# A change to a kernel

A Trainium2 kernel in raw Bass. Each change is traced through the code before it is run; then its result is given, and at the end why.

## The inputs

From the reference program:

~~~python
kernel_name = 'mk_hybrid_d1_jaxref_r8_9e6b59'
~~~

The reference program's inputs, by name, type and shape:

~~~text
L0_attn_a_x: float32 [8, 256, 256]
L0_attn_a_w_qkv: float32 [256, 768]
L0_attn_a_w_out: float32 [256, 256]
L0_attn_a_q_gain: float32 [16]
L0_attn_b_key: float32 [2, 256, 256]
L0_attn_b_value: float32 [2, 256, 256]
L0_attn_b_Wqkv: float32 [768, 256]
L0_attn_b_Wproj: float32 [256, 256]
L0_attn_b_bproj: float32 [256]
L0_ffn_router_w: float32 [256, 64]
L0_ffn_router_bias: float32 [64]
L0_ffn_wg: float32 [64, 256, 64]
L0_ffn_wu: float32 [64, 256, 64]
L0_ffn_wd: float32 [64, 64, 256]
L0_ffn_swg: float32 [2, 256, 256]
L0_ffn_swu: float32 [2, 256, 256]
L0_ffn_swd: float32 [2, 256, 256]
~~~

## The kernel

This version passes the check below. Parts that the changes do not touch are left out, as marked.

~~~python
from contextlib import ExitStack
import numpy as np
import concourse.bass as bass
from concourse import mybir
F32 = mybir.dt.float32
BF16 = mybir.dt.bfloat16
I32 = mybir.dt.int32
U32 = mybir.dt.uint32
ALU = mybir.AluOpType
ACT = mybir.ActivationFunctionType
AX = mybir.AxisListType
P = 128
B, S, D = 8, 256, 256
NT = B * S // P
TB = S // P
GT = 4
GROUPS = NT // GT
KC = D // P
H, HD = 16, 16
VW = 32
E, FF, K = 64, 64, 4
SH = 512
SC = SH // P
# ... lines 24 to 36 left out
        self.sem, self.per_run = sem, per_run
# ... lines 38 to 40 left out
def pipeline(eng, items, depth, unroll, step):
    first = 2 * depth
    loops = (items - first) // unroll
    flags = lambda s: [0 <= s - d < items for d in range(depth + 1)]
    for s in range(first):
        step(s, s % unroll, flags(s))
    with eng.Fori(0, loops) as i:
        for j in range(unroll):
            step(i * unroll + (first + j), (first + j) % unroll, [True] * (depth + 1))
    for s in range(first + loops * unroll, items + depth):
        step(s, s % unroll, flags(s))
def build(nc, t):
    with ExitStack() as ctx:
        def sb(name, shape, dt=F32):
            return ctx.enter_context(nc.sbuf_tensor(name, shape, dt))
        def signal(name, per_run=0):
            return Signal(ctx.enter_context(nc.semaphore(name)), per_run)
        X = sb("X", [P, NT, D])
        stats = sb("stats", [P, NT, 6])
        mv = sb("mv", [P, NT, 2])
        ve = sb("ve", [P, NT])
        rstd = sb("rstd", [P, NT])
# ... lines 63 to 69 left out
        ident = sb("ident", [P, P])
        cb = sb("cb", [P, 5 * P], BF16)
        identb, mask_s, mask_t, ltri, onesb = (cb[:, i * P:(i + 1) * P] for i in range(5))
# ... lines 73 to 77 left out
        headsel = sb("headsel", [P, 2 * KC, P])
        cs = sb("cs", [P, 2, S])
        gain = sb("gain", [P, KC])
        wqk = [sb(f"wqk{r}", [P, KC, 2 * D]) for r in range(2)]
        wv = [sb(f"wv{r}", [P, KC, D]) for r in range(2)]
        wo = [sb(f"wo{r}", [P, KC, D]) for r in range(2)]
        bproj = sb("bproj", [P, D])
        rw = sb("rw", [P, KC, E])
        rb = sb("rb", [P, E])
        iot = sb("iot", [P, E])
        iotb = sb("iotb", [P, E], BF16)
        jcol = sb("jcol", [P, 1])
        swg = sb("swg", [P, KC, SH])
# ... lines 91 to 101 stand in the diff
        xnt_all = big[:, NT * D:].rearrange("p (c n) -> p c n", c=KC)
        y_all = big[:, NT * D:].rearrange("p (i d) -> p i d", i=NT)
        arena = sb("arena", [P, 12288])
# ... lines 105 to 113 left out
        gring = [big[:, NT * D + D * i:NT * D + D * (i + 1)] for i in range(GRING)]
        tmp = sb("tmp", [P, 8800])
# ... lines 116 to 132 left out
        nmx = [tmp[:, 128 + 4 * i:132 + 4 * i] for i in range(2)]
# ... lines 134 to 137 left out
        pairk = tmp[:, 3840:4096].bitcast(BF16).rearrange("p (a n) -> p a n", a=GT)
        msum = tmp[:, 256:320].bitcast(BF16)
        gk = tmp[:, 184:192]
        gs = tmp[:, 192:194]
        gr = tmp[:, 194:196]
        ex = tmp[:, 2304:2304 + NT * E].rearrange("p (i e) -> p i e", i=NT)
        prod = tmp[:, 512:1536]
        msk = [tmp[:, 3584 + 128 * i:3712 + 128 * i].bitcast(BF16) for i in range(2)]
        cum = [tmp[:, 1600:1632].bitcast(BF16), tmp[:, 320:352].bitcast(BF16)]
# ... lines 147 to 163 stand in the diff
        xdt = [tmp[:, 5120 + 512 * i:5632 + 512 * i].rearrange("p (c n) -> p c n", c=KC) for i in range(4)]
        eh = [tmp[:, 2048 + 128 * i:2176 + 128 * i] for i in range(4)]
        eth = [tmp[:, 3456 + 128 * i:3584 + 128 * i] for i in range(2)]
        eg = [tmp[:, 3712 + 128 * i:3840 + 128 * i] for i in range(2)]
        zero = sb("zero", [P, D])
        ps = [ctx.enter_context(nc.psum_tensor(f"ps{i}", [P, 512], F32)) for i in range(8)]
# ... lines 170 to 174 left out
        ve_ready, rstd_ready = signal("ve_ready", 2), signal("rstd_ready", 4)
# ... lines 176 to 187 left out
        both_ready = signal("both_ready")
        neg_out, neg_spread = signal("neg_out", 16), signal("neg_spread", 16)
        hot_in, hot_ready = signal("hot_in"), signal("hot_ready", 3)
# ... lines 191 to 203 stand in the diff
        sd_done, sx_added = signal("sd_done", 8), signal("sx_added", 8)
        fixed_in = [signal(f"fixed_in{i}", 80 * FIXED // FRING) for i in range(FRING // GROUP)]
        over_in = [signal(f"over_in{i}", 64 * FIXED // RING) for i in range(RING)]
# ... lines 207 to 211 left out
        g_in = [signal(f"g_in{i}", 16 * NT * K // GRING) for i in range(GRING)]
        g_used = signal("g_used", NT * K)
        bstat_done, baggr_done = signal("bstat_done"), signal("baggr_done")
        bve_ready, brstd_ready, stored = signal("bve_ready"), signal("brstd_ready"), signal("stored")
        FIRST = ("ident", "rotm", "headsum", "headsel", "cs", "gain", "wqk0", "wv0")
        CONSTS = [(cload, "cload"), (ident[:, :], "ident"), (rotm[:, :], "rotm"), (headsum[:, :], "headsum"), (headsel[:, :, :], "headsel"),
# ... lines 218 to 231 left out
        cum0, cum_half, disp = signal("cum0"), signal("cum_half", GROUPS), signal("disp")
        disp_base = [0]
# ... lines 234 to 272 left out
                    sp.dma_start(hot[KR + 8 * part:KR + 8 * part + 8, 8 * half:8 * half + 8], t["ident"][0:8, 0:8]).then_inc(hot_in.sem, 16)
# ... lines 274 to 334 left out
        def _(pool):
            pool.memset(mhalf[:, :], -0.5).then_inc(vpad.sem, 1)
            pool.wait_ge(vpad.sem, 1)
            def rsqrt_variance(run, n):
                pool.wait_ge(*ve_ready(run, n))
                for tiles in (slice(0, TB), slice(TB, NT)):
                    pool.tensor_tensor(rstd[:, tiles], ve[:, tiles], mhalf[:, tiles], ALU.pow).then_inc(rstd_ready.sem, 1)
            for r in range(2):
# ... lines 343 to 369 left out
                def spread_maxima(b, q):
                    pool.wait_ge(*neg_out(r, b * 2 + q + 1))
                    pool.wait_ge(*vb_ready(r, min(b + 2, B)))
                    pool.tensor_copy(qs[b % 3][KR:KM, 8 * q:8 * q + 8, :],
                                     negmax[KR:KM, q:q + 1, :].broadcast_to([KM - KR, 8, S])).then_inc(neg_spread.sem, 1)
                copy_v(0)
                copy_v(1)
                for s in range(B + 1):
# ... lines 378 to 383 left out
                    if s == 0:
                        for i in range(2):
                            pool.wait_ge(*parts_stored[i](r, 128 * B // 2))
# ... lines 387 to 399 stand in the diff
                    for k in range(K):
                        pool.indirect_dma_start(xd[:, :], bass.IndirectOffsetOnAxis(ap=slot[:, i, k:k + 1], axis=0),
                                                xn_all[:, i, :], None).then_inc(scattered.sem, 16)
                def load_rows(s):
# ... lines 404 to 406 left out
                    else:
                        pv = pool.value_load(te[0:1, over_pair(s // 2):over_pair(s // 2) + 1], min_val=0, max_val=EMPTY)
                        pool.dma_start(xpair[i], rows_of(xd, s), cond=(pv & 127) < E).then_inc(xd_in[i].sem, 16)
                def store_over(s):
                    pv = pool.value_load(te[0:1, over_pair(s // 2):over_pair(s // 2) + 1], min_val=0, max_val=EMPTY)
# ... lines 412 to 414 left out
                pool.wait_ge(*te_ready(r, 1))
                pool.wait_ge(*scattered(r, 16 * NT * K))
# ... lines 417 to 445 left out
        def _(pe):
            pe.wait_ge(consts_in.sem, 16 * len(FIRST))
            for r in range(2):
# ... lines 449 to 501 left out
                def scores(b, h):
# ... lines 503 to 506 left out
                    bank = score_bank(n)
                    for tt in range(TB):
                        keys = (tt + 1) * P if causal(r) else S
                        at = tt * P if causal(r) else tt * S
# ... lines 511 to 515 left out
                def probs(b, h):
# ... lines 517 to 522 left out
                    bank = ps[2 + h % 2]
# ... lines 524 to 597 left out
                if r == 1:
                    def turn_tile(b):
                        pe.wait_ge(yt1_ready.sem, max(b - 1, 0))
                        for tt in range(TB):
                            for c in range(KC):
                                mm = pe.transpose(ps[b % 2][:, c * S + tt * P:c * S + tt * P + P],
                                                  y_all[:, b * TB + tt, c * P:(c + 1) * P], ident[:, :])
                        mm.then_inc(yT1_done.sem, 1)
                    def project_tile(b):
                        pe.wait_ge(yt1_ready.sem, b + 1)
                        pe.wait_ge(x1_added.sem, max(b - 1, 0))
                        for tt in range(TB):
                            for c in range(KC):
                                mm = pe.matmul(ps[6 + b % 2][:, tt * D:(tt + 1) * D], ytb[b % 2][:, c * S + tt * P:c * S + tt * P + P],
                                               wo[r][:, c, :], start=(c == 0), stop=(c == KC - 1))
# ... lines 613 to 615 left out
                    for b in range(B):
                        if b + 1 < B:
                            turn_tile(b + 1)
# ... lines 619 to 629 stand in the diff
                    pe.wait_ge(*xnt_ready(r, 2 * g + 2))
                    pe.wait_ge(*lg_read(r, g - 1))
# ... lines 632 to 691 stand in the diff
                    pe.wait_ge(*ext_ready(r, s - 1))
                    for tt in range(2):
                        for c in range(KC):
                            mm = pe.transpose(ps[s % 2][:, c * 2 * P + tt * P:c * 2 * P + tt * P + P],
                                              xpair[s % XRING][:, tt, c * P:(c + 1) * P], ident[:, :])
# ... lines 697 to 735 left out
        def _(act):
            def copy(dst, src):
                return act.activation(dst, src, ACT.Copy)
# ... lines 739 to 743 left out
            for r in range(2):
                barrier(act, "act")
                def project_step(s, i, has):
# ... lines 747 to 763 left out
                    for side in range(2):
                        if has[0]:
# ... lines 766 to 770 left out
                            act.activation(qr[i][:, side * 512:(side + 1) * 512], ps[1 + side][:, :], ACT.Copy,
                                           scale=HD ** -0.5 if r == 1 and side == 0 else 1.0).then_inc(qk_raw.sem, 1)
# ... lines 773 to 786 left out
                def second_part(n, k):
                    act.wait_ge(*res_ready(r, n + 1))
                    copy(pt[k][:, 1, :], res).then_inc(p2_ready.sem, 1)
# ... lines 790 to 793 left out
                def take_turned(b):
                    act.wait_ge(yT_done.sem, b + 1)
                    act.wait_ge(op_done.sem, b)
                    copy(yt, ps[6][:, :]).then_inc(yt_ready.sem, 1)
                def take_maxima(b, q):
                    act.wait_ge(*mT_done(r, b * 2 + q + 1))
                    act.wait_ge(*neg_spread(r, b * 2 + q - 1))
                    copy(negmax[KR:KM, q, :], ps[7][KR:KM, 0:S]).then_inc(neg_out.sem, 1)
                def take_group(b, g):
                    act.wait_ge(*pv_done(r, b * 4 + g + 1))
                    act.wait_ge(*oT_done(r, b * 4 + g - 1))
                    copy(ot[g % 2], ps[4][:, g % 2 * S:g % 2 * S + S]).then_inc(ot_ready.sem, 1)
                def exponent(b, h):
# ... lines 807 to 810 left out
                    act.activation(prob[h % 8][:, 0:n], ps[2 + h % 2][:, 0:n], ACT.Exp).then_inc(exp_ready.sem, 1)
# ... lines 812 to 826 left out
                if r == 1:
                    for b in range(B):
                        act.wait_ge(yT1_done.sem, b + 1)
                        act.wait_ge(op1_done.sem, max(b - 1, 0))
                        copy(ytb[b % 2], ps[b % 2][:, :]).then_inc(yt1_ready.sem, 1)
# ... lines 832 to 860 stand in the diff
                    act.wait_ge(*egu_done(r, j - 3))
                    copy(xdt[j % 4].rearrange("p c n -> p (c n)"), ps[j % 2][:, :]).then_inc(ext_ready.sem, 1)
                def first_results(j):
                    act.wait_ge(*ed_done(r, j + 1))
                    act.wait_ge(*y_out[j % YRING](r, 16 * (j // YRING)))
                    copy(ypair[j % YRING][:, 0, :], down_bank(j, 0)[:, 0:D]).then_inc(ya_ready.sem, 1)
                def tanh_gate(j):
                    act.wait_ge(*egu_done(r, j + 1))
                    act.wait_ge(*eg_ready(r, j - 1))
                    act.activation(eth[j % 2], ps[2 + j % 2][:, 0:P], ACT.Tanh, scale=0.5).then_inc(eth_ready.sem, 1)
# ... lines 871 to 890 left out
        def _(dve):
# ... lines 892 to 894 left out
            for i in range(NT):
                if i % (NT // 4) == 0:
                    dve.wait_ge(x_in[i // (NT // 4)].sem, 16)
                dve.bn_stats(stats[:, i, :], X[:, i, :]).then_inc(stat_b.sem, 1)
            dve.wait_ge(stat_b.sem, NT)
            for i in range(NT):
                dve.bn_aggr(mv[:, i, :], stats[:, i, :]).then_inc(stat_done.sem, 1)
# ... lines 902 to 911 left out
            def normalise(b, done):
                for tt in range(TB):
                    at = bass.ds(b * TB + tt, 1)
# ... lines 915 to 917 left out
            def combine(run, b, i):
                for m in range(TB * K):
# ... lines 920 to 924 left out
                    at = bass.ds(b * TB + tt, 1)
# ... lines 926 to 945 left out
            for r in range(2):
# ... lines 947 to 949 left out
                def project_step(s, i, has):
# ... lines 951 to 974 left out
                    if has[last]:
# ... lines 976 to 981 left out
                        if r == 1:
                            xb = X[:, bass.ds((s - 1) * TB, TB), :]
# ... lines 984 to 1014 left out
                def maximum(b, h):
                    bank = score_bank(b * H + h)
                    dve.wait_ge(*s1_done(r, b * H + h + 1))
                    if causal(r):
                        ins = dve.tensor_reduce(mx[:, :, h], bank[:, 0:3 * P].rearrange("p (a n) -> p a n", a=3), AX.X, ALU.max, negate=True)
                    else:
                        ins = dve.tensor_reduce(mx[:, 0:TB, h], bank[:, :].rearrange("p (t n) -> p t n", t=TB), AX.X, ALU.max, negate=True)
                    ins.then_inc(mx_ready.sem, 1)
                def split_maxima(b, q):
# ... lines 1024 to 1026 left out
                    hi, mid, lo = (mparts[:, q, :, 8 * k:8 * k + 8] for k in range(3))
# ... lines 1028 to 1039 left out
                    dve.tensor_tensor(lo, left, mid, ALU.subtract).then_inc(lo_ready.sem, 1)
                def add_out(s, added, out):
                    b = s - 1
                    xb = X[:, bass.ds(b * TB, TB), :]
                    dve.tensor_tensor(xb, xb, out[:, :].rearrange("p (t d) -> p t d", t=TB), ALU.add).then_inc(added.sem, 1)
                    dve.wait_ge(added.sem, s)
                    settle()
                    for tt in range(TB):
                        dve.bn_stats(stats[:, bass.ds(b * TB + tt, 1), :].rearrange("p a o -> p (a o)"),
                                     X[:, bass.ds(b * TB + tt, 1), :].rearrange("p a d -> p (a d)")).then_inc(stat_a.sem, 1)
# ... lines 1050 to 1065 left out
                if r == 1:
                    dve.wait_ge(bias_added.sem, B)
                    for b in range(B + 1):
                        if b < B:
                            dve.wait_ge(op1_done.sem, b + 1)
                            xb = X[:, b * TB:b * TB + TB, :]
                            dve.tensor_tensor(xb, xb, ps[6 + b % 2][:, :].rearrange("p (t d) -> p t d", t=TB), ALU.add).then_inc(x1_added.sem, 1)
                        if b >= 1:
                            dve.wait_ge(x1_added.sem, b)
                            for i in range((b - 1) * TB, b * TB):
                                dve.bn_stats(stats[:, i, :], X[:, i, :]).then_inc(stat_a.sem, 1)
                barrier(dve, "dve")
                dve.wait_ge(*stat_a(r, 2 * B))
                for i in range(NT):
                    dve.bn_aggr(mv[:, i, :], stats[:, i, :]).then_inc(stat_done.sem, 1)
                stat_at += NT
                dve.wait_ge(stat_done.sem, stat_at)
# ... lines 1083 to 1094 stand in the diff
                    dve.tensor_tensor(lb.rearrange("p (t e) -> p t e", t=GT), lg,
                                      rb[:, :].rearrange("p (a e) -> p a e", a=1).broadcast_to([P, GT, E]), ALU.add).then_inc(topk.sem, 1)
                    dve.wait_ge(*ex_ready(r, g - 1))
                    dve.tensor_reduce(nmx[g % 2], lg, AX.X, ALU.max, negate=True).then_inc(nmx_ready.sem, 1)
                    dve.wait_ge(topk.sem, c0 + 1)
                    for a in range(GT):
                        dve.max(m8[:, 8 * a:8 * a + 8], lb[:, a * E:(a + 1) * E]).then_inc(topk.sem, 1)
                    dve.wait_ge(topk.sem, c0 + 1 + GT)
                    for a in range(GT):
                        dve.max_index(i8[:, 8 * a:8 * a + 8], m8[:, 8 * a:8 * a + 8], lb[:, a * E:(a + 1) * E]).then_inc(topk.sem, 1)
# ... lines 1105 to 1117 stand in the diff
                    dve.wait_ge(*rank_done(r, g - 1))
                    dve.tensor_tensor(m, pairk[:, :, 0:E], pairk[:, :, E:2 * E], ALU.add).then_inc(msk_ready.sem, 1)
                    dve.wait_ge(*msk_ready(r, g + 1))
                    dve.sem_inc(lg_read.sem, 1)
                    dve.tensor_tensor(msum, msk[g % 2][:, 0:2 * E], msk[g % 2][:, 2 * E:4 * E], ALU.add).then_inc(msum_ready.sem, 1)
                    dve.wait_ge(*msum_ready(r, g + 1))
                    dve.tensor_tensor(cumh, cum[g % 2], msum[:, 0:E], ALU.add).then_inc(cum_half.sem, 1)
                    dve.wait_ge(*cum_half(r, g + 1))
                    dve.wait_ge(*rank_done(r, g))
                    dve.tensor_tensor(cum[(g + 1) % 2], cumh, msum[:, E:2 * E], ALU.add).then_inc(cum_ready.sem, 1)
                d = [0]
                def link(ins):
# ... lines 1130 to 1182 stand in the diff
                    dve.wait_ge(gate.sem, c0 + 2)
                    dve.tensor_reduce(gs, gk.rearrange("p (t k) -> p t k", t=TB), AX.X, ALU.add).then_inc(gate.sem, 1)
# ... lines 1185 to 1212 stand in the diff
                    dve.wait_ge(*eth_ready(r, j + 1))
                    dve.scalar_tensor_tensor(out=eg[j % 2], in0=eth[j % 2], scalar=1.0, in1=bank[:, 0:P],
                                             op0=ALU.add, op1=ALU.mult).then_inc(eg_ready.sem, 1)
                    dve.wait_ge(*eg_ready(r, j + 1))
                    dve.wait_ge(*ed_done(r, j - 3))
                    dve.scalar_tensor_tensor(out=eh[j % 4], in0=eg[j % 2], scalar=0.5, in1=bank[:, P:2 * P],
                                             op0=ALU.mult, op1=ALU.mult).then_inc(eh_ready.sem, 1)
                def second_results(j):
                    dve.wait_ge(*ed_done(r, j + 1))
                    dve.wait_ge(*y_out[j % YRING](r, 16 * (j // YRING)))
                    dve.tensor_copy(ypair[j % YRING][:, 1, :], down_bank(j, 1)[:, 0:D]).then_inc(yv_ready.sem, 1)
# ... lines 1224 to 1235 left out
def constants():
# ... lines 1237 to 1245 left out
    half = HD // 2
# ... lines 1247 to 1258 left out
    return dict(cload=cload, ident=eye, rotm=rotm, cs=cs, headsum=headsum, headsel=headsel,
                iot=np.tile(np.arange(E, dtype=np.float32), (P, 1)), jcol=np.arange(P, dtype=np.float32)[:, None])
# ... lines 1261 to 1295 left out
~~~

## The check

Each version is built for the chip and then run in the instruction-level simulator with its race detector on. The run must end, and the outputs must be finite and agree with the reference within bounds. A version can fail by a data race, a semaphore race, a deadlock, NaN or inf, wrong values, a read of memory that it has not written, or a refusal by the build. The simulator fills memory that was never written with NaN and refuses most reads of bytes that still belong to an earlier tile.

## Change 1, to the kernel above

~~~diff
--- before.py
+++ after.py
@@ -91,11 +91,9 @@
         swu = sb("swu", [P, KC, SH])
         swd = sb("swd", [P, SC, D])
         oh = sb("oh", [P, NT, K, E], BF16)
-        rank = sb("rank", [P, NT, E])
         comb = sb("comb", [P, NT, K])
         slot = sb("slot", [P, NT, K], I32)
         te = sb("te", [1, P // 2], I32)
-        eidx = sb("eidx", [P, NT, K])
         big = sb("big", [P, 2 * NT * D])
         v_all = big[:, 0:NT * D].rearrange("p (i h d) -> p i h d", i=NT, h=H)
         xn_all = big[:, 0:NT * D].rearrange("p (i d) -> p i d", i=NT)
@@ -147,17 +145,17 @@
         cumh = tmp[:, 352:384].bitcast(BF16)
         cnt_i = tmp[:, 1664:1728].bitcast(I32)
         ntf = tmp[:, 1728:1792]
-        incl = tmp[:, 1792:1856]
-        base = tmp[:, 1856:1920]
+        tiles = [tmp[:, 1792:1856], tmp[:, 1856:1920]]
         one64 = tmp[:, 1920:1984]
         cmp = tmp[:, 1984:2048]
         tef = tmp[:, 2048:2049]
+        slotf = tmp[:, 2052:2068]
+        owner = tmp[:, 2068:2072]
+        ends = [tmp[:, 2112:2176], tmp[:, 2176:2240]]
         duo = sb("duo", [1, P])[:, :]
-        slotf = tmp[:, 2052:2068]
-        slotmap = tmp[:, 4096:5120]
-        near, ov_i, rk_i = (tmp[:, 2068 + 16 * k:2084 + 16 * k].bitcast(I32) for k in range(3))
-        ov_f, rk_f, far = (tmp[:, 2116 + 16 * k:2132 + 16 * k] for k in range(3))
-        home = tmp[:, 2176:2240]
+        slotmap = tmp[:, 4096:4352].rearrange("p (i e) -> p i e", i=GT)
+        far = tmp[:, 4352:4608].rearrange("p (i e) -> p i e", i=GT)
+        old_at, new_at, moved, grown, limit = (tmp[:, 4608 + 64 * k:4672 + 64 * k] for k in range(5))
         sth = tmp[:, 5120:6144]
         sg = [tmp[:, 6144 + 1024 * i:7168 + 1024 * i].rearrange("p (c n) -> p c n", c=SC) for i in range(2)]
         ypair = [tmp[:, 512 * i:512 * i + 512].rearrange("p (t d) -> p t d", t=2) for i in range(YRING)]
@@ -191,13 +189,13 @@
         s2_done, exp_ready, pv_done = signal("s2_done", 128), signal("exp_ready", 128), signal("pv_done", 32)
         ot_ready, oT_done, rs_ready, y_ready = (signal(n, 32) for n in ("ot_ready", "oT_done", "rs_ready", "y_ready"))
         yT_done, yt_ready, op_done, x_added = (signal(n) for n in ("yT_done", "yt_ready", "op_done", "x_added"))
-        rn_ready, rT_done = signal("rn_ready", 16), signal("rT_done", 8)
+        rn_ready, rT_done = signal("rn_ready", GT), signal("rT_done", 8)
         lg_read = signal("lg_read", GROUPS)
         xnt_ready, gate = signal("xnt_ready", 8), signal("gate", 4 * B)
         lg_done, nmx_ready, ex_ready = signal("lg_done", GROUPS), signal("nmx_ready", GROUPS), signal("ex_ready", GROUPS)
         topk = signal("topk")
         msk_ready, rank_done, rank_out = signal("msk_ready", GROUPS), signal("rank_done", GROUPS), signal("rank_out", GROUPS)
-        cum_ready, cnt_done = signal("cum_ready", GROUPS), signal("cnt_done", 1)
+        cum_ready, rp_ready = signal("cum_ready", GROUPS), signal("rp_ready", NT - GT)
         slot_ready, tef_ready, teT_done, te_ready = signal("slot_ready", 4), signal("tef_ready", 1), signal("teT_done", 1), signal("te_ready", 1)
         zeroed, scattered = signal("zeroed"), signal("scattered", 16 * NT * K)
         gu_done, sth_ready, sga_ready, sg_ready = signal("gu_done", 16), signal("sth_ready", 16), signal("sga_ready", 16), signal("sg_ready", 16)
@@ -387,13 +385,13 @@
                         mark_heads(2)
                 pool.wait_ge(*neg_spread(r, 2 * B))
                 rsqrt_variance(r, 2 - r)
-                for i in range(NT):
-                    if i == 0 or i == TB:
-                        pool.wait_ge(*rstd_ready(r, 2 * (2 - r) - 1 + (i > 0)))
+                pool.wait_ge(*rstd_ready(r, 2 * (2 - r)))
+                for i in range(GT, NT):
                     pool.tensor_scalar(xn_all[:, i, :], X[:, i, :], mv[:, i, 0:1], rstd[:, i:i + 1],
-                                       ALU.subtract, ALU.mult).then_inc(rn_ready.sem, 1)
+                                       ALU.subtract, ALU.mult).then_inc(rp_ready.sem, 1)
                 pool.wait_ge(zeroed.sem, 16 * B)
-                pool.wait_ge(*rn_ready(r, NT))
+                pool.wait_ge(*rn_ready(r, GT))
+                pool.wait_ge(*rp_ready(r, NT - GT))
                 for i in range(NT):
                     if i % 4 == 0:
                         pool.wait_ge(*slot_ready(r, i // 4 + 1))
@@ -619,11 +617,14 @@
                         project_tile(b)
                 barrier(pe, "pe")
                 def turn_normal(b):
-                    pe.wait_ge(*rn_ready(r, b * TB + TB))
-                    pe.wait_ge(*xnt_ready(r, b - 1))
+                    if b < 2:
+                        pe.wait_ge(*rn_ready(r, b * TB + TB))
+                    else:
+                        pe.wait_ge(*rp_ready(r, b * TB + TB - GT))
+                    pe.wait_ge(*xnt_ready(r, b))
                     for tt in range(TB):
                         for c in range(KC):
-                            mm = pe.transpose(ps[6 + b % 2][:, c * S + tt * P:c * S + tt * P + P],
+                            mm = pe.transpose(ps[7][:, c * S + tt * P:c * S + tt * P + P],
                                               xn_all[:, b * TB + tt, c * P:(c + 1) * P], ident[:, :])
                     mm.then_inc(rT_done.sem, 1)
                 def logits(g):
@@ -632,60 +633,64 @@
                     pe.wait_ge(*nmx_ready(r, g - 1))
                     pe.wait_ge(*ex_ready(r, g - 1))
                     for a in range(GT):
+                        at = g % 2 * S + a * E
                         for c in range(KC):
-                            mm = pe.matmul(ps[1 + g % 2][:, a * E:(a + 1) * E], xnt_all[:, c, (g * GT + a) * P:(g * GT + a + 1) * P],
+                            mm = pe.matmul(ps[5][:, at:at + E], xnt_all[:, c, (g * GT + a) * P:(g * GT + a + 1) * P],
                                            rw[:, c, :], start=(c == 0), stop=(c == KC - 1))
                     mm.then_inc(lg_done.sem, 1)
                 def ranks(g):
                     pe.wait_ge(*msk_ready(r, g + 1))
-                    pe.wait_ge(*cum_ready(r, g))
+                    pe.wait_ge(*cum_ready(r, g + 1))
                     pe.wait_ge(*rank_out(r, g))
                     for a in range(GT):
-                        at = ps[3][:, a * E:(a + 1) * E]
+                        at = ps[6][:, a * E:(a + 1) * E]
                         pe.matmul(at, ltri, msk[g % 2][:, a * E:(a + 1) * E], start=True, stop=False)
                         for earlier in range(a):
                             pe.matmul(at, onesb, msk[g % 2][:, earlier * E:(earlier + 1) * E], start=False, stop=False)
-                        mm = pe.matmul(at, onesb, cum[g % 2], start=False, stop=True)
-                    mm.then_inc(rank_done.sem, 1)
+                        pe.matmul(at, onesb, cum[g % 2], start=False, stop=True)
+                    pe.matmul(ps[6][:, GT * E:GT * E + E], onesb, cum[(g + 1) % 2], start=True, stop=True).then_inc(rank_done.sem, 1)
+                def shared_in(s, half):
+                    pe.wait_ge(*sg_ready(r, max(2 * s - 1 + half, 0)))
+                    pe.wait_ge(*xnt_ready(r, s + 1))
+                    for w, bank in ((swg, ps[half]), (swu, ps[2 + half])):
+                        for j in range(2):
+                            ch = half * 2 + j
+                            for c in range(KC):
+                                mm = pe.matmul(bank[:, j * S:(j + 1) * S], w[:, c, ch * P:(ch + 1) * P],
+                                               xnt_all[:, c, s * S:s * S + S], start=(c == 0), stop=(c == KC - 1))
+                    mm.then_inc(gu_done.sem, 1)
+                def shared_out(s):
+                    pe.wait_ge(*sg_ready(r, s * 2 + 2))
+                    pe.wait_ge(*sx_added(r, s))
+                    for tt in range(TB):
+                        for ch in range(SC):
+                            mm = pe.matmul(ps[4][:, tt * D:(tt + 1) * D], sg[s % 2][:, ch, tt * P:(tt + 1) * P],
+                                           swd[:, ch, :], start=(ch == 0), stop=(ch == SC - 1))
+                    mm.then_inc(sd_done.sem, 1)
                 turn_normal(0)
                 turn_normal(1)
                 logits(0)
-                for g in range(GROUPS):
-                    if g + 1 < GROUPS:
-                        turn_normal(2 * g + 2)
-                        turn_normal(2 * g + 3)
-                        logits(g + 1)
-                    ranks(g)
-                pe.wait_ge(*cum_ready(r, GROUPS))
-                pe.matmul(ps[4][:, 0:E], onesb, cum[0], start=True, stop=True).then_inc(cnt_done.sem, 1)
-                pe.wait_ge(*xnt_ready(r, B))
-                pe.wait_ge(*ex_ready(r, GROUPS))
-                pe.wait_ge(*nmx_ready(r, GROUPS))
-                pe.wait_ge(*lg_read(r, GROUPS))
-                pe.wait_ge(*rank_out(r, GROUPS))
-                def shared_step(s, i, has):
-                    for half in range(2):
-                        if has[0]:
-                            pe.wait_ge(*sg_ready(r, s * 2 + half if half == 0 else s * 2))
-                            for w, bank in ((swg, ps[half]), (swu, ps[2 + half])):
-                                for j in range(2):
-                                    ch = half * 2 + j
-                                    for c in range(KC):
-                                        mm = pe.matmul(bank[:, j * S:(j + 1) * S], w[:, c, ch * P:(ch + 1) * P],
-                                                       xnt_all[:, c, bass.ds(s * S, S)], start=(c == 0), stop=(c == KC - 1))
-                            mm.then_inc(gu_done.sem, 1)
-                    if isinstance(s, int) and s == 0:
+                turn_normal(2)
+                turn_normal(3)
+                for s in range(B + 1):
+                    if s < B:
+                        shared_in(s, 0)
+                    if s == 0:
+                        logits(1)
+                    if s >= 1:
+                        shared_out(s - 1)
+                    if s in (1, 2):
+                        turn_normal(2 * s + 2)
+                        turn_normal(2 * s + 3)
+                    if s < B:
+                        shared_in(s, 1)
+                    if s in (1, 2):
+                        logits(s + 1)
+                    if s in (0, 1, 2, 4):
+                        ranks(min(s, 3))
+                    if s == 5:
                         pe.wait_ge(*tef_ready(r, 1))
-                        pe.transpose(ps[5][0:1, 0:P], tef, ident[:, :]).then_inc(teT_done.sem, 1)
-                    if has[1]:
-                        pe.wait_ge(*sg_ready(r, s * 2))
-                        pe.wait_ge(*sx_added(r, s - 1))
-                        for tt in range(TB):
-                            for ch in range(SC):
-                                mm = pe.matmul(ps[4][:, tt * D:(tt + 1) * D], sg[1 - i][:, ch, tt * P:(tt + 1) * P],
-                                               swd[:, ch, :], start=(ch == 0), stop=(ch == SC - 1))
-                        mm.then_inc(sd_done.sem, 1)
-                pipeline(pe, B, 1, 2, shared_step)
+                        pe.transpose(ps[6][0:1, 3 * P:4 * P], tef, ident[:, :]).then_inc(teT_done.sem, 1)
                 barrier(pe, "pe")
                 def turn_rows(s):
                     pe.wait_ge(*xd_in[s % XRING](r, 16 * (s // XRING + 1)))
@@ -832,29 +837,28 @@
                 barrier(act, "act")
                 def keep_turned(b):
                     act.wait_ge(*rT_done(r, b + 1))
-                    copy(xnt_all[:, :, b * S:b * S + S], ps[6 + b % 2][:, :].rearrange("p (c n) -> p c n", c=KC)).then_inc(xnt_ready.sem, 1)
-                keep_turned(0)
-                keep_turned(1)
-                for g in range(GROUPS):
-                    if g + 1 < GROUPS:
-                        keep_turned(2 * g + 2)
-                        keep_turned(2 * g + 3)
+                    copy(xnt_all[:, :, b * S:b * S + S], ps[7][:, :].rearrange("p (c n) -> p c n", c=KC)).then_inc(xnt_ready.sem, 1)
+                def exponents(g):
                     act.wait_ge(*nmx_ready(r, g + 1))
                     for a in range(GT):
-                        ins = act.activation(ex[:, g * GT + a, :], ps[1 + g % 2][:, a * E:(a + 1) * E],
-                                             ACT.Exp, bias=nmx[g % 2][:, a:a + 1])
+                        at = g % 2 * S + a * E
+                        ins = act.activation(ex[:, g * GT + a, :], ps[5][:, at:at + E], ACT.Exp, bias=nmx[g % 2][:, a:a + 1])
                     ins.then_inc(ex_ready.sem, 1)
-                    act.wait_ge(*rank_done(r, g + 1))
-                    copy(rank[:, g * GT:g * GT + GT, :],
-                         ps[3][:, 0:GT * E].rearrange("p (t e) -> p t e", t=GT)).then_inc(rank_out.sem, 1)
-                def shared_step(s, i, has):
-                    if has[0]:
-                        for half in range(2):
-                            act.wait_ge(*gu_done(r, s * 2 + half + 1))
-                            act.wait_ge(*sg_ready(r, s * 2 + half - 1))
-                            act.activation(sth[:, half * 512:(half + 1) * 512], ps[half][:, :], ACT.Tanh,
-                                           scale=0.5).then_inc(sth_ready.sem, 1)
-                pipeline(act, B, 1, 2, shared_step)
+                def shared_tanh(s, half):
+                    act.wait_ge(*gu_done(r, s * 2 + half + 1))
+                    act.wait_ge(*sg_ready(r, max(s * 2 + half - 1, 0)))
+                    act.activation(sth[:, half * 512:(half + 1) * 512], ps[half][:, :], ACT.Tanh, scale=0.5).then_inc(sth_ready.sem, 1)
+                for b in range(4):
+                    keep_turned(b)
+                exponents(0)
+                for s in range(B):
+                    shared_tanh(s, 0)
+                    if s in (1, 2):
+                        keep_turned(2 * s + 2)
+                        keep_turned(2 * s + 3)
+                    if s in (1, 2, 4):
+                        exponents(min(s, 3))
+                    shared_tanh(s, 1)
                 barrier(act, "act")
                 def keep_rows(j):
                     act.wait_ge(*eT_done(r, j + 1))
@@ -1083,12 +1087,15 @@
                 make_rstd(r, 2 - r)
                 dve.memset(cum[0], 0.0).then_inc(cum0.sem, 1)
                 dve.memset(one64, 1.0).then_inc(cum0.sem, 1)
-                dve.wait_ge(cum0.sem, 2 * r + 2)
+                dve.memset(limit, float(P)).then_inc(cum0.sem, 1)
+                dve.memset(tiles[1], 0.0).then_inc(cum0.sem, 1)
+                dve.tensor_scalar(old_at, iot[:, :], float(P), None, ALU.mult).then_inc(cum0.sem, 1)
+                dve.wait_ge(cum0.sem, 5 * r + 5)
                 if r == 0:
                     dve.tensor_copy(iotb[:, :], iot[:, :]).then_inc(topk.sem, 1)
-                for g in range(GROUPS):
-                    c0 = 1 + 12 * (g + r * GROUPS)
-                    lg = ps[1 + g % 2][:, 0:GT * E].rearrange("p (t e) -> p t e", t=GT)
+                def pick(g):
+                    c0 = 1 + 11 * (g + r * GROUPS)
+                    lg = ps[5][:, g % 2 * S:g % 2 * S + GT * E].rearrange("p (t e) -> p t e", t=GT)
                     ohg = oh[:, g * GT:g * GT + GT, :, :]
                     m = msk[g % 2].rearrange("p (t e) -> p t e", t=GT)
                     dve.wait_ge(*lg_done(r, g + 1))
@@ -1105,13 +1112,12 @@
                     dve.wait_ge(topk.sem, c0 + 1 + 2 * GT)
                     picked = i8.rearrange("p (t k) -> p t k", t=GT)[:, :, 0:K]
                     dve.tensor_copy(idxb.rearrange("p (t k) -> p t k", t=GT), picked).then_inc(topk.sem, 1)
-                    dve.tensor_copy(eidx[:, g * GT:g * GT + GT, :], picked).then_inc(topk.sem, 1)
-                    dve.wait_ge(topk.sem, c0 + 11)
+                    dve.wait_ge(topk.sem, c0 + 10)
                     dve.tensor_tensor(ohg.rearrange("p t k e -> p (t k) e"),
                                       iotb[:, :].rearrange("p (a e) -> p a e", a=1).broadcast_to([P, GT * K, E]),
                                       idxb.rearrange("p (a o) -> p a o", o=1).broadcast_to([P, GT * K, E]),
                                       ALU.is_equal).then_inc(topk.sem, 1)
-                    dve.wait_ge(topk.sem, c0 + 12)
+                    dve.wait_ge(topk.sem, c0 + 11)
                     oh2 = ohg.rearrange("p t k e -> p t (k e)")
                     dve.tensor_tensor(pairk, oh2[:, :, 0:2 * E], oh2[:, :, 2 * E:4 * E], ALU.add).then_inc(pairk_ready.sem, 1)
                     dve.wait_ge(*pairk_ready(r, g + 1))
@@ -1130,53 +1136,55 @@
                     d[0] += 1
                     ins.then_inc(disp.sem, 1)
                     dve.wait_ge(disp.sem, disp_base[0] + d[0])
-                dve.wait_ge(*cnt_done(r, 1))
-                link(dve.tensor_scalar(cnt_i, ps[4][:, 0:E], float(P - 1), None, ALU.add))
-                link(dve.tensor_single_scalar(cnt_i, cnt_i, 7, ALU.arith_shift_right))
-                link(dve.tensor_copy(ntf, cnt_i))
-                link(dve.tensor_scalar(ntf, ntf, -1.0, 0.0, ALU.add, ALU.max))
-                link(dve.tensor_tensor_scan(incl, one64, ntf, 0.0, ALU.mult, ALU.add))
-                link(dve.tensor_tensor(base, incl, ntf, ALU.subtract))
-                link(dve.tensor_scalar(base, base, float(B * S), None, ALU.mult))
-                link(dve.tensor_scalar(home, eidx[:, :, :].rearrange("p i k -> p (i k)"), float(P), None, ALU.mult))
-                dve.wait_ge(*rank_out(r, GROUPS))
-                sm = slotmap.rearrange("p (i e) -> p i e", i=NT)
-                link(dve.tensor_tensor(sm, rank[:, :, :], base.rearrange("p (a e) -> p a e", a=1).broadcast_to([P, NT, E]), ALU.add))
-                for q in range(4):
-                    for i in range(4):
-                        ii = 4 * q + i
-                        ins = dve.tensor_tensor(prod[:, i * 256:(i + 1) * 256].rearrange("p (k e) -> p k e", k=K), oh[:, ii, :, :],
-                                                sm[:, ii:ii + 1, :].broadcast_to([P, K, E]), ALU.mult)
+                def place(g):
+                    now, was = tiles[g % 2], tiles[(g + 1) % 2]
+                    end = ends[g % 2]
+                    over = lambda table: table.rearrange("p (a e) -> p a e", a=1).broadcast_to([P, GT, E])
+                    rank = ps[6][:, 0:GT * E].rearrange("p (i e) -> p i e", i=GT)
+                    dve.wait_ge(*rank_done(r, g + 1))
+                    link(dve.tensor_scalar(cnt_i, ps[6][:, GT * E:GT * E + E], float(P - 1), None, ALU.add))
+                    dve.tensor_tensor(far, rank, over(limit), ALU.is_ge)
+                    link(dve.tensor_single_scalar(cnt_i, cnt_i, 7, ALU.arith_shift_right))
+                    dve.tensor_tensor(slotmap, rank, over(old_at), ALU.add).then_inc(rank_out.sem, 1)
+                    link(dve.tensor_copy(ntf, cnt_i))
+                    link(dve.tensor_scalar(now, ntf, -1.0, 0.0, ALU.add, ALU.max))
+                    link(dve.tensor_tensor(grown, now, was, ALU.subtract))
+                    link(dve.tensor_tensor_scan(end, one64, grown, 0.0 if g == 0 else ends[(g + 1) % 2][:, E - 1:E], ALU.mult, ALU.add))
+                    link(dve.tensor_tensor(new_at, end, now, ALU.subtract))
+                    link(dve.tensor_scalar(new_at, new_at, float(P), float((E - 1) * P), ALU.mult, ALU.add))
+                    link(dve.tensor_tensor(moved, new_at, old_at, ALU.subtract))
+                    link(dve.tensor_tensor(far, far, over(moved), ALU.mult))
+                    dve.wait_ge(*rank_out(r, g + 1))
+                    link(dve.tensor_tensor(slotmap, slotmap, far, ALU.add))
+                    for a in range(GT):
+                        ins = dve.tensor_tensor(prod[:, a * 256:(a + 1) * 256].rearrange("p (k e) -> p k e", k=K), oh[:, g * GT + a, :, :],
+                                                slotmap[:, a:a + 1, :].broadcast_to([P, K, E]), ALU.mult)
                     link(ins)
                     link(dve.tensor_reduce(slotf, prod.rearrange("p (a e) -> p a e", e=E), AX.X, ALU.add))
-                    start = home[:, 16 * q:16 * q + 16]
-                    link(dve.tensor_copy(near, slotf))
-                    dve.tensor_single_scalar(ov_i, near, 11, ALU.arith_shift_right)
-                    link(dve.tensor_single_scalar(rk_i, near, B * S - 1, ALU.bitwise_and))
-                    dve.tensor_copy(ov_f, ov_i)
-                    link(dve.tensor_copy(rk_f, rk_i))
-                    dve.tensor_scalar(far, rk_f, float(P), None, ALU.is_ge)
-                    link(dve.tensor_scalar(ov_f, ov_f, float(P), float((E - 1) * P), ALU.mult, ALU.add))
-                    link(dve.tensor_tensor(ov_f, ov_f, start, ALU.subtract))
-                    dve.tensor_tensor(rk_f, rk_f, start, ALU.add)
-                    link(dve.tensor_tensor(ov_f, ov_f, far, ALU.mult))
-                    dve.tensor_tensor(slot[:, 4 * q:4 * q + 4, :].rearrange("p i k -> p (i k)"), ov_f, rk_f, ALU.add).then_inc(slot_ready.sem, 1)
-                    dve.wait_ge(*slot_ready(r, q + 1))
-                link(dve.tensor_scalar(cmp, incl, jcol[:, 0:1], None, ALU.is_le))
-                dve.tensor_reduce(tef, cmp, AX.X, ALU.add).then_inc(tef_ready.sem, 1)
-                dve.wait_ge(*teT_done(r, 1))
-                link(dve.tensor_copy(duo, ps[5][0:1, 0:P]))
-                two = duo.rearrange("p (m t) -> p m t", t=2)
-                link(dve.scalar_tensor_tensor(out=two[:, :, 0], in0=two[:, :, 1], scalar=128.0, in1=two[:, :, 0], op0=ALU.mult, op1=ALU.add))
-                dve.tensor_copy(te[:, :], two[:, :, 0]).then_inc(te_ready.sem, 1)
-                disp_base[0] += d[0]
+                    dve.tensor_copy(slot[:, 4 * g:4 * g + 4, :].rearrange("p i k -> p (i k)"), slotf).then_inc(slot_ready.sem, 1)
+                    link(dve.scalar_tensor_tensor(out=grown, in0=grown, scalar=0.0, in1=moved, op0=ALU.is_gt, op1=ALU.mult))
+                    dve.tensor_scalar(limit, now, float(P), float(P), ALU.mult, ALU.add)
+                    link(dve.tensor_tensor(old_at, old_at, grown, ALU.add))
+                    link(dve.tensor_scalar(cmp, end, jcol[:, 0:1], None, ALU.is_le))
+                    link(dve.tensor_reduce(owner[:, g:g + 1], cmp, AX.X, ALU.add))
+                    dve.wait_ge(*slot_ready(r, g + 1))
+                def name_tiles():
+                    link(dve.scalar_tensor_tensor(out=owner[:, 0:3], in0=owner[:, 0:3], scalar=float(E), in1=owner[:, 0:3],
+                                                  op0=ALU.is_lt, op1=ALU.mult))
+                    dve.tensor_reduce(tef, owner, AX.X, ALU.add).then_inc(tef_ready.sem, 1)
+                def share_tiles():
+                    dve.wait_ge(*teT_done(r, 1))
+                    link(dve.tensor_copy(duo, ps[6][0:1, 3 * P:4 * P]))
+                    two = duo.rearrange("p (m t) -> p m t", t=2)
+                    link(dve.scalar_tensor_tensor(out=two[:, :, 0], in0=two[:, :, 1], scalar=128.0, in1=two[:, :, 0], op0=ALU.mult, op1=ALU.add))
+                    dve.tensor_copy(te[:, :], two[:, :, 0]).then_inc(te_ready.sem, 1)
                 def gates(b):
                     c0 = b * 4 + r * (4 * B)
-                    ohb = oh[:, bass.ds(b * TB, TB), :, :].rearrange("p t k e -> p (t k) e")
+                    ohb = oh[:, b * TB:b * TB + TB, :, :].rearrange("p t k e -> p (t k) e")
                     pr = prod[:, 0:TB * K * E]
                     for tt in range(TB):
                         ins = dve.tensor_tensor(pr[:, tt * K * E:(tt + 1) * K * E].rearrange("p (k e) -> p k e", k=K), ohb[:, tt * K:(tt + 1) * K, :],
-                                                ex[:, bass.ds(b * TB + tt, 1), :].broadcast_to([P, K, E]), ALU.mult)
+                                                ex[:, b * TB + tt:b * TB + tt + 1, :].broadcast_to([P, K, E]), ALU.mult)
                     ins.then_inc(gate.sem, 1)
                     dve.wait_ge(gate.sem, c0 + 1)
                     dve.tensor_reduce(gk, pr.rearrange("p (a e) -> p a e", e=E), AX.X, ALU.add).then_inc(gate.sem, 1)
@@ -1185,28 +1193,65 @@
                     dve.wait_ge(gate.sem, c0 + 3)
                     dve.reciprocal(gr, gs).then_inc(gate.sem, 1)
                     dve.wait_ge(gate.sem, c0 + 4)
-                    dve.tensor_tensor(comb[:, bass.ds(b * TB, TB), :], gk.rearrange("p (t k) -> p t k", t=TB),
+                    dve.tensor_tensor(comb[:, b * TB:b * TB + TB, :], gk.rearrange("p (t k) -> p t k", t=TB),
                                       gr.rearrange("p (t o) -> p t o", o=1).broadcast_to([P, TB, K]), ALU.mult)
-                def shared_step(s, i, has):
-                    if has[0]:
-                        for half in range(2):
-                            lo, hi = half * 512, (half + 1) * 512
-                            dve.wait_ge(*sth_ready(r, s * 2 + half + 1))
-                            dve.scalar_tensor_tensor(out=sth[:, lo:hi], in0=sth[:, lo:hi], scalar=1.0, in1=ps[half][:, :],
-                                                     op0=ALU.add, op1=ALU.mult).then_inc(sga_ready.sem, 1)
-                            dve.wait_ge(*sga_ready(r, s * 2 + half + 1))
-                            if half == 0:
-                                dve.wait_ge(*sd_done(r, s - 1 if not isinstance(s, int) or s else 0))
-                            dve.scalar_tensor_tensor(out=sg[i][:, 2 * half:2 * half + 2, :].rearrange("p c n -> p (c n)"),
-                                                     in0=sth[:, lo:hi], scalar=0.5, in1=ps[2 + half][:, :],
-                                                     op0=ALU.mult, op1=ALU.mult).then_inc(sg_ready.sem, 1)
-                    if has[0]:
-                        gates(s)
-                    if has[1]:
-                        dve.wait_ge(*sd_done(r, s))
-                        xb = X[:, bass.ds((s - 1) * TB, TB), :]
-                        dve.tensor_tensor(xb, xb, ps[4][:, :].rearrange("p (t d) -> p t d", t=TB), ALU.add).then_inc(sx_added.sem, 1)
-                pipeline(dve, B, 1, 2, shared_step)
+                def shared_gate(s):
+                    for half in range(2):
+                        lo, hi = half * 512, (half + 1) * 512
+                        dve.wait_ge(*sth_ready(r, s * 2 + half + 1))
+                        dve.scalar_tensor_tensor(out=sth[:, lo:hi], in0=sth[:, lo:hi], scalar=1.0, in1=ps[half][:, :],
+                                                 op0=ALU.add, op1=ALU.mult).then_inc(sga_ready.sem, 1)
+                        dve.wait_ge(*sga_ready(r, s * 2 + half + 1))
+                        if half == 0:
+                            dve.wait_ge(*sd_done(r, max(s - 1, 0)))
+                        dve.scalar_tensor_tensor(out=sg[s % 2][:, 2 * half:2 * half + 2, :].rearrange("p c n -> p (c n)"),
+                                                 in0=sth[:, lo:hi], scalar=0.5, in1=ps[2 + half][:, :],
+                                                 op0=ALU.mult, op1=ALU.mult).then_inc(sg_ready.sem, 1)
+                def add_shared(s):
+                    dve.wait_ge(*sd_done(r, s + 1))
+                    xb = X[:, s * TB:s * TB + TB, :]
+                    dve.tensor_tensor(xb, xb, ps[4][:, :].rearrange("p (t d) -> p t d", t=TB), ALU.add).then_inc(sx_added.sem, 1)
+                for half in range(2):
+                    dve.wait_ge(*rstd_ready(r, 2 * (2 - r) - 1 + half))
+                    for i in range(half * TB, half * TB + TB):
+                        dve.tensor_scalar(xn_all[:, i, :], X[:, i, :], mv[:, i, 0:1], rstd[:, i:i + 1],
+                                          ALU.subtract, ALU.mult).then_inc(rn_ready.sem, 1)
+                pick(0)
+                shared_gate(0)
+                place(0)
+                pick(1)
+                shared_gate(1)
+                dve.wait_ge(*rp_ready(r, NT - GT))
+                add_shared(0)
+                place(1)
+                pick(2)
+                shared_gate(2)
+                add_shared(1)
+                place(2)
+                shared_gate(3)
+                add_shared(2)
+                pick(3)
+                shared_gate(4)
+                add_shared(3)
+                place(3)
+                name_tiles()
+                shared_gate(5)
+                add_shared(4)
+                share_tiles()
+                disp_base[0] += d[0]
+                gates(0)
+                gates(1)
+                shared_gate(6)
+                add_shared(5)
+                gates(2)
+                gates(3)
+                gates(4)
+                shared_gate(7)
+                add_shared(6)
+                gates(5)
+                gates(6)
+                gates(7)
+                add_shared(7)
                 barrier(dve, "dve")
                 def gated(j):
                     bank = ps[2 + j % 2]
~~~

### Trace

1. The diff in order.
 - Buffers: `rank` and `eidx` go.
 - `tmp` map: `incl`, `base`, `home` and the int scratch go. `tiles` 1792:1920, `owner` 2068:2072, `ends` 2112:2240, `slotmap` 4096:4352, `far` 4352:4608 and five tables at 4608:4928 come in.
 - Signals: `rn_ready` becomes GT=4, `cnt_done` goes, `rp_ready` is 12 per run.
 - Pool: normalises tiles 4 to 15 only.
 - PE: turns use ps[7], logits use halves of ps[5], ranks and counts use ps[6], the shared FFN uses ps[0..4]; all are interleaved by hand.
 - ACT: same interleaving, and the rank copy is gone.
 - DVE: five setup ops, `pick`, `place`, `name_tiles`, `share_tiles`, a normalise of tiles 0 to 3, and a straight-line order.

2. Space. Two SBUF tensors disappear and none is added. One semaphore leaves and one enters. No growth.

3. `tmp` overlaps. The printed live ranges from column 512 up are prod 512:1536, cum[0] 1600:1632, cnt_i 1664:1728, ntf to 1792, tiles to 1920, one64 to 1984, cmp to 2048, tef 2048, slotf 2052:2068, owner to 2072, ends 2112:2240, ex 2304:3328, msk 3584:3840, pairk to 4096, slotmap and far to 4608, tables to 4928, sth 5120:6144, sg 6144:8192. They are disjoint. The homes of `lb`, `m8`, `i8` and `idxb` are in left-out lines.

4. Setup. Five DVE ops increment `cum0`, and the wait is `5 * r + 5`: 5, then 10. `tiles[1]` is zeroed as `was` for g=0, `limit` is 128 and `old_at` is 128e. `iot` was read at this same point before, with no DMA wait in between, so its load wait is earlier. Closed.

5. `topk`. Per group there are 1 (lb) + 4 (max) + 4 (max_index) + 1 (idxb) + 1 (oh) = 11. The waits are c0+1, +5, +9, +10, +11 with `c0 = 1 + 11 * (...)`. The dropped `eidx` increment matches.

6. Normalisation. DVE waits `rstd_ready` 3 and 4 in run 0 (5 and 6 in run 1) and increments `rn_ready` to 4. PE turn 0 waits 2 and turn 1 waits 4. Turn 2 waits `rp_ready` 2 and turn 7 waits 12. Pool reads X tiles 4 to 15 while DVE later adds into X. Does an add meet a Pool read? `dve.wait_ge(*rp_ready(r, NT - GT))` stands before `add_shared(0)`, so no. The scatter waits both `rn_ready` 4 and `rp_ready` 12. `big` aliases V, but DVE writes after its barrier, and Pool's rstd depends on DVE's `ve_ready` after it.

7. Deadlock, first trips. PE issues turns 0 and 1, logits 0, turns 2 and 3, in(0,0), logits 1 (xnt 4), in(0,1), then ranks 0 (msk 1, cum 1). DVE pick(0) needs only `lg_done` 1. ACT exponents(0) needs nmx 1, then tanh(0,*) needs gu 1 and 2. DVE gate 0 brings sg to 2; place(0) has rank_done 1; pick(1) has lg_done 2. PE in(1,0) needs sg 1. out(0) needs sg 2. Turn 5 needs xnt 5, which ACT gives after tanh(1,0) (gu 3). logits 2 needs xnt 6, ex 1, lg_read 1. ranks 1 needs rank_out 1, given by place(0). DVE gate 1 needs tanh(1,1), behind exponents(1), which needs nmx 2 from pick(1), already issued. It progresses.

8. Middle and last. s=2: out(1) needs sx_added 1 from `add_shared(0)`, before place(1). logits 3 needs xnt 8, ex 2. ranks 2 needs msk 3 from pick(2), before gate 2, and rank_out 2 from place(1). s=3: out(2) needs sx_added 2. s=4: out(3) needs sx_added 3; ACT exponents(3) needs nmx 4 from pick(3), placed before gate 4. ranks(3) needs rank_out 3. s=5: the tef transpose needs name_tiles, which precedes gate 5. share_tiles waits teT, and PE reaches it after in(5,1) with sg 10. s=8: out(7) needs sg 16 and sx_added 7. No cycle.

9. Buffer reuse. in(s,half) waits sg_ready 2s-1+half, exactly the last gate that read ps[half] and ps[2+half]. `sth` halves wait the same count. `sg[s % 2]` is rewritten after sd_done s-1, which is out(s-2). ps[4] waits sx_added s. ps[7] waits xnt_ready b. pick(g) writes cum[(g+1)%2] after rank_done g, whose ranks(g-1) was its last reader. PE now reads both cum buffers and waits cum_ready g+1. Closed.

10. ps[6]. Each rank column group finishes before the next `start=True`, and the count matmul at columns 256:320 comes last. The Trainium skill's PSUM page says first_mm clears bits, not data, so finished columns keep their values. place reads counts, then `far`, then slotmap, whose increment is rank_out; ranks(g+1) waits it. The tef transpose at 384:512 comes after tef_ready, beyond all rank reads.

11. ps[5]. logits(1) writes columns 256:511. Can pick(0) or exponents(0) still be reading 0:255? Yes: logits(1) waits only xnt 4 and trivially zero counts of lg_read, nmx and ex. Similarly logits(2) and exponents(1) both become ready after xnt 6. Bytes differ: half g%2 is rewritten only after lg_read g-1 and ex_ready g-1, so there is no byte race. The skill's PSUM page calls same-bank, same-quadrant overlap by two engines a collision on hardware. Whether the check counts it with disjoint columns is not shown. The unchanged `take_group` reads `ps[4][:, g % 2 * S:...]` in halves too, suggestive of the same double buffering, but its PE waits are left out. This stays an open risk.

12. ACT against DVE on ps[5]: pick(g) for g ≥ 1 follows a gate whose sth_ready came behind exponents(g-1) on ACT's strict FIFO, and exponents(g) waits nmx_ready. They are separated.

13. Slots. now = max(ceil(cnt/128)-1, 0), and `end` is the running sum of growth, seeded from the previous group's last column. A new overflow rank has tile index t-1 in [was, now), so its slot is (E-1+end-now)*128 + rank, which is `new_at` + rank. Ranks below `limit` = (was+1)*128 use `old_at`, the latest growth or home. Example: cnt 100 then 300 gives now 2, end 2 if first, new_at 63*128 = 8064; rank 128 goes to 8192, the first overflow row. Ranks 100 to 127 stay home. Exact in fp32.

14. Owners. A tile of group g gets 64 from earlier groups (zeroed by is_lt) and 0 from later ones; the sum is its expert. An unused tile gives 64 from column 3 alone. The printed consumer tests only `(pv & 127) < E`. Expert order among overflow tiles is no longer sorted; nothing printed relies on it.

15. Same-engine hazards in place. `far` and `limit` have no own increment. Is `far` visible when multiplied? Several linked ops complete between, and the VectorE page says one intervening DVE op removes the stale read. slotmap has `dve.wait_ge(*rank_out(r, g + 1))`. The scan's initial value is a [P,1] pointer; the same page speaks of tensor_tensor_scan with a pointer scalar. PSUM operands appear once per instruction.

16. Gates. No ex_ready wait is printed, but gates(0) follows gate 5, whose sth_ready 12 lies behind exponents(3) on ACT. `gate` values c0 = 4b + 32r run in order b = 0..7. `disp_base` is advanced after the last link.

17. Weighing. Counts, order, slots and reuse all close. The riskiest new access is logits(g+1) into ps[5] beside readers of group g; its bytes are kept apart by `at = g % 2 * S + a * E` together with the lg_read and ex_ready waits. Shared bank use is the remaining doubt, ahead of unseen scratch addresses. The forecast is a pass.

Verdict before the run: it passes the check (chance of passing: 75 in 100).

### Result

The version failed with a data race.

~~~text
PsumBankConflict: PSUM bank conflict (core 0): PE WRITE(ps5) and the earlier DVE READ(ps5) both use PSUM bank 5, partitions 0-31, and nothing orders them: the earlier instruction is DVE instruction #449 and engine PE is only synchronized with DVE instructions through #447.
Prior Instruction I-19394 : DVE TensorReduce wait:S[ex_ready]>=0 out=[dt.float32@tmp_set+128:[[8800, 128], [1, 4]]] in=[dt.float32@ps5_set:[[512, 128], [64, 4], [1, 64]]] op=AluOpType.max axis=AxisListType.X negate=True  update:S[nmx_ready]++1
Current Instruction I-10572 :  PE Matmult wait:S[ex_ready]>=0 out=[dt.float32@ps5_set+256:[[512, 128], [1, 64]]] in=[dt.float32@rw_set:[[128, 128], [1, 64]], dt.float32@big_set+4608:[[8192, 128], [1, 128]]] start_tensor_calc=True stop_tensor_calc=False tile_size=(128, 128) tile_position=(0, 0) 
~~~

## Trying a fix

Step 11 is confirmed: the PE write at `ps5_set+256` is `logits(1)`, and DVE #449 is `pick(0)`'s max over `ps5`, updating `nmx_ready`. PE's `ex_ready` wait is for 0; DVE is ordered through #447. Every `logits(g)` must follow group g-1's readers, not g-2's.

~~~diff
--- before.py
+++ after.py
@@ -630,7 +630,7 @@
                 def logits(g):
                     pe.wait_ge(*xnt_ready(r, 2 * g + 2))
-                    pe.wait_ge(*lg_read(r, g - 1))
-                    pe.wait_ge(*nmx_ready(r, g - 1))
-                    pe.wait_ge(*ex_ready(r, g - 1))
+                    pe.wait_ge(*lg_read(r, g))
+                    pe.wait_ge(*nmx_ready(r, g))
+                    pe.wait_ge(*ex_ready(r, g))
                     for a in range(GT):
                         at = g % 2 * S + a * E
~~~

The three counts now cover `pick(g-1)` and `exponents(g-1)`, so bank 5 has one user at a time. `logits(1)` to `logits(3)` wait on picks and exponents whose inputs PE has already issued, and `pick` raises `lg_read` before its second `rank_done` wait; no cycle appears. No count total or space changes. The other banks are guarded whole. Unseen scratch addresses under the new `tmp` tables, or wrong values hidden by the race, remain the risk. Chance of passing: 82 in 100.

The patched version passed the check.

The run confirms that waits on g order `logits(g)` after every reader of group g-1; the patched version was not run on a chip. This cures the fault. It gives up the overlap of `logits(g)` with group g-1's readers, so the halves in `at` no longer buy any. The three waits were tested only together. By the printed lines `exponents(g-1)` waits for `nmx_ready`, which comes from the last read of the bank in `pick(g-1)`, so `ex_ready` at g already covers both readers; `lg_read`, raised after the mask is made, orders more than bank 5 needs. The printed waits on `ps[6]` and `ps[7]` already cover their last readers, so no other place needs mending.

## Why change 1 failed

The rule that decides the case comes from the message and the Trainium skill's PSUM page: two engines must be ordered per bank and quadrant, disjoint columns included. Before the change, `ps[1 + g % 2]` put adjacent groups in different banks, so waits on g - 1 were enough.

A chip would be harmed whenever the accesses overlap in time: that page reports a collision error and mostly wrong reads. Whether they overlap in this schedule was not measured.

The trace in hindsight. Step 11 went wrong, with step 17 building on it when it said that reuse closes. Step 11 found the pair and the trivially zero waits, then answered "Bytes differ" and left the bank rule as an open risk.

The check's wording names data races but not PSUM banks; only the result shows that it counts a bank conflict as one. The PSUM page measures collisions at disjoint columns too, so step 11 already held a finding. Its appeal to `take_group`, which halves ps[4], was no evidence.

Step 12 separates ACT from DVE correctly, but never separates PE from either. `logits(2)` and `logits(3)` had the same gap: their counts stopped at group g-2, and the patched version's waits on g order them too. The recounts of `topk` (11 per group) and `cum0` (5) hold.

To carry over. When a change folds buffers from two PSUM banks into halves of one, recheck every wait that allowed the next write beside the previous group's reads: order between two engines is owed per bank and quadrant. Where no other wait gives that order, as here, a wait of g - 1 must become g.
